# A change to a kernel

A Trainium2 kernel in raw Bass. Each change is traced through the code before it is run; then its result is given, and at the end why.

## The inputs

From the reference program:

~~~python
kernel_name = 'mk_flamingo_gated_d1_seqx_r8_f01f62'
~~~

The reference program's inputs, by name, type and shape:

~~~text
x: float32 [4, 256, 256]
fside_BxS2xS2_0: float32 [4, 256, 256]
ctx_1024: float32 [4, 256, 128]
g_xattn: float32 [1]
g_ffn: float32 [1]
L0_ffn_expert_wealth: float32 [8]
L0_ffn_conf_W: float32 [8, 256]
L0_ffn_conf_b: float32 [8]
L0_ffn_base_gate: float32 [256, 896]
L0_ffn_base_up: float32 [256, 896]
L0_ffn_base_down: float32 [896, 256]
L0_ffn_gate_A: float32 [8, 256, 64]
L0_ffn_gate_B: float32 [8, 64, 896]
L0_ffn_up_A: float32 [8, 256, 64]
L0_ffn_up_B: float32 [8, 64, 896]
L0_ffn_down_A: float32 [8, 896, 64]
L0_ffn_down_B: float32 [8, 64, 256]
~~~

## The kernel

This version passes the check below. Parts that the changes do not touch are left out, as marked.

~~~python
from contextlib import ExitStack
import concourse.bass as bass
from concourse import mybir
ALU = mybir.AluOpType
ACT = mybir.ActivationFunctionType
F32 = mybir.dt.float32
F32R = mybir.dt.float32r
I32 = mybir.dt.int32
U32 = mybir.dt.uint32
BF16 = mybir.dt.bfloat16
AX_X = mybir.AxisListType.X
P = 128
EPS = 1e-6
LN_EPS = 1e-5
QMAX = 127.0
ROUND = 1.5 * 2.0 ** 23
BIG = 3.0e38
GE = 2
def pair_tiles(pairs, groups):
    return (pairs + groups * (P - 1)) // P
def products_of(m):
    def split_product(outs, hi, lo, whi, wlo, first, last):
        n = len(outs)
        for i in range(n):
            m.matmul(outs[i], hi, whi[i], start=first, stop=False, skip_group_check=True)
        for i in range(n):
            m.matmul(outs[i], hi, wlo[i], start=False, stop=False, skip_group_check=True)
        for i in range(n):
            ins = m.matmul(outs[i], lo, whi[i], start=False, stop=last, skip_group_check=True)
        return ins
    return split_product
def build(nc, x, fside, ctxw, g_xattn, g_ffn, wealth, conf_W, conf_b,
          base_gate, base_up, base_down, gate_A, gate_B, up_A, up_B, down_A, down_B, xn, gun, yg, out):
    NB, S, H = x.shape
    I2 = ctxw.shape[2]
    E, _, R = gate_A.shape
    I = base_gate.shape[1]
    ER = E * R
    SCALING = 16.0 / 64.0
    TB = S // P
    NT = NB * TB
    HC, EC, IC = H // P, ER // P, I // P
    IH = I // 2
    K = 2
    NG = K * NT
    PAIRS = NG * P
    G = E // GE
    GR = GE * R
    PT = pair_tiles(PAIRS, G)
# ... lines 50 to 53 left out
    with stack:
        def sem(name):
            return stack.enter_context(nc.semaphore(name))
        def sb(name, shape, dt=F32, scope=stack):
            return scope.enter_context(nc.sbuf_tensor(name, shape, dt))
        def ps(name, shape, dt=F32, scope=stack):
            return scope.enter_context(nc.psum_tensor(name, shape, dt))
        xs_all = sb("x_resid", [P, NT, H])
        ident = sb("ident", [P, P])
# ... lines 63 to 76 left out
        share = sb("share", [P, K, NT])
# ... lines 78 to 82 left out
        with part1:
            def s1(name, shape, dt=F32):
                return sb(name, shape, dt, part1)
# ... lines 86 to 107 left out
            cWT_lo = s1("cWT_lo", [P, HC, E], F32R)
            rows = s1("rows", [P, 2, E])
            gin = s1("gin", [P, 2])
            bids = s1("bids", [P, NT, E])
            eq = s1("eq", [P, NT, E])
            pick = s1("pick", [P, K, NT, E])
            pickb = s1("pickb", [P, NG, G], BF16)
# ... lines 115 to 144 left out
                q1 = sb("q1", [P, 4, NB, H], F32, quant)
# ... lines 146 to 150 left out
                hq = sb("hq", [P, 2, TB, S], F32, quant)
# ... lines 152 to 154 left out
            with quant:
                sb("x2_rows", [P, 2, NB, H], F32, quant)
                x2T_hi = sb("x2T_hi", [P, NB, HC, S], F32R, quant)
                x2T_lo = sb("x2T_lo", [P, NB, HC, S], F32R, quant)
                brow = sb("brow", [P, 2, 2, I], F32, quant)
                atrow = sb("atrow", [P, NG, P], BF16, quant)
        part2 = ExitStack()
        with part2:
            def s2(name, shape, dt=F32):
                return sb(name, shape, dt, part2)
            Wd_hi = s2("Wd_hi", [P, IC, H + GR], F32R)
            Wd_lo = s2("Wd_lo", [P, IC, H + GR], F32R)
            xin = s2("xin", [P, H])
            xT_hi = s2("xT_hi", [P, HC, P], F32R)
            xT_lo = s2("xT_lo", [P, HC, P], F32R)
            xa = s2("xa", [P, 2, GE, R])
            xaT_hi = s2("xaT_hi", [P, 2, P], F32R)
            xaT_lo = s2("xaT_lo", [P, 2, P], F32R)
            gb = s2("gb", [P, I])
            hbuf = s2("hbuf", [P, I])
            hT_hi = s2("hT_hi", [P, IC, P], F32R)
            hT_lo = s2("hT_lo", [P, IC, P], F32R)
# ... lines 177 to 187 left out
        psum = ExitStack()
        with psum:
            A = [ps(f"bank{i}", [P, 512], F32, psum) for i in range(8)]
        psum = ExitStack()
        with psum:
            Ab = [ps(f"bankb{i}", [P, 1024], BF16, psum) for i in range(8)]
        psum = ExitStack()
# ... lines 195 to 212 left out
        s_diagw, s_wbc, s_wrow, s_mm1, s_deq1 = sem("s_diagw"), sem("s_wbc"), sem("s_wrow"), sem("s_mm1"), sem("s_deq1")
        s_sg, s_a = sem("s_sg"), sem("s_a")
        s_ratio2, s_sq2, s_srs2 = sem("s_ratio2"), sem("s_sq2"), sem("s_srs2")
        s_diag2, s_bc2, s_smooth2, s_am2, s_inv2 = sem("s_diag2"), sem("s_bc2"), sem("s_smooth2"), sem("s_am2"), sem("s_inv2")
        s_scaled2, s_clip2, s_q2i, s_q2Tp, s_q2T = sem("s_scaled2"), sem("s_clip2"), sem("s_q2i"), sem("s_q2Tp"), sem("s_q2T")
        s_diagc, s_cbc, s_crow, s_mm2, s_deq2, s_x1 = sem("s_diagc"), sem("s_cbc"), sem("s_crow"), sem("s_mm2"), sem("s_deq2"), sem("s_x1")
        s_gate = sem("s_gate")
        s_bg, s_bu, s_bgc, s_buc = sem("s_bg"), sem("s_bu"), sem("s_bgc"), sem("s_buc")
        d_bn = [sem("d_bn0"), sem("d_bn1")]
        s_stat2, s_var2, s_std2, s_rstd2, s_x2 = sem("s_stat2"), sem("s_var2"), sem("s_std2"), sem("s_rstd2"), sem("s_x2")
        s_x2Tp, s_x2hi, s_x2lo, s_cWTp, s_cWT, s_conf = sem("s_x2Tp"), sem("s_x2hi"), sem("s_x2lo"), sem("s_cWTp"), sem("s_cWT"), sem("s_conf")
        s_logit, s_sig, s_bids, s_route, s_dif, s_share = sem("s_logit"), sem("s_sig"), sem("s_bids"), sem("s_route"), sem("s_dif"), sem("s_share")
        s_zero = sem("s_zero")
        s_before, s_onesb, s_iota = sem("s_before"), sem("s_onesb"), sem("s_iota")
        s_before0 = sem("s_before0")
        s_pickb, s_rank, s_atrow, s_attrib, s_sorted, s_plan = (sem("s_pickb"), sem("s_rank"), sem("s_atrow"), sem("s_attrib"),
# ... lines 229 to 242 left out
        def view(n):
            return raw[:, n % 2, :]
        def add(moves, hi, lo, width):
            chunks.append((moves, hi, lo, width))
        for gu, w in enumerate((base_gate, base_up)):
            for c in range(HC):
                add([(view(len(chunks))[:, 0:I], w[c * P:(c + 1) * P, :])], Wbase_hi[:, gu, c, :], Wbase_lo[:, gu, c, :], I)
        CH_BASE = len(chunks)
# ... lines 251 to 255 left out
        CH_A = len(chunks)
# ... lines 257 to 260 left out
        CH_B = len(chunks)
# ... lines 262 to 266 left out
        CH_DA = len(chunks)
        add([(view(CH_DA).rearrange("p (g h) -> p g h", g=G), down_B.rearrange("(g a) r h -> (a r) g h", a=GE))],
            WdB_hi[:, :, :].rearrange("p g h -> p (g h)"), WdB_lo[:, :, :].rearrange("p g h -> p (g h)"), G * H)
        CH_1 = len(chunks)
# ... lines 271 to 275 left out
        NCH = len(chunks)
        landed = []
        for n in range(NCH):
            landed.append((landed[n - 2] if n >= 2 else 0) + 16 * len(chunks[n][0]))
        def results(b, k):
            g0 = (k * NT + TB * b) * P
            return yg[g0:g0 + TB * P, :].rearrange("(t p) h -> p t h", p=P)
        block = stack.enter_context(nc.Block())
# ... lines 284 to 303 left out
        def _(pool):
# ... lines 305 to 324 left out
            def split_lo(n):
                _, hi, lo, width = chunks[n]
                src = raw[:, n % 2, 0:width]
                if n >= CH_1:
                    src = src.rearrange("p (c h) -> p c h", h=H)
                pool.wait_ge(s_whi, n + 1)
                g.tensor_tensor(lo, src, hi, ALU.subtract).then_inc(s_wlo, 1)
            for n in range(CH_1):
                split_lo(n)
            def gather(j):
                if j:
                    pool.wait_ge(s_xT, j)
                g.indirect_dma_start(out=xin[:, :], out_offset=None, in_=xn,
                                     in_offset=bass.IndirectOffsetOnAxis(ap=tok[:, j:j + 1], axis=0)).then_inc(d_xin, 16)
            def gather_base(j):
                if j >= 2:
                    pool.wait_ge(s_gadd, j - 1)
                    pool.wait_ge(s_uadd, j - 1)
                g.indirect_dma_start(out=bin_[:, j % 2].rearrange("p a i -> p (a i)"), out_offset=None, in_=gun,
                                     in_offset=bass.IndirectOffsetOnAxis(ap=tok[:, j:j + 1], axis=0)).then_inc(d_bin[j % 2], 16)
            def scatter(j):
                pool.wait_ge(s_yc, j + 1)
                g.indirect_dma_start(out=yg, out_offset=bass.IndirectOffsetOnAxis(ap=dest[:, j:j + 1], axis=0),
                                     in_=yb[:, :], in_offset=None).then_inc(d_y, 16)
            pool.wait_ge(s_plan, 1)
            pool.wait_ge(d_xn, 16 * NB)
            gather(0)
            for i in range(2):
                pool.wait_ge(d_bn[i], 16 * NT // 2)
            gather_base(0)
            gather_base(1)
# ... lines 356 to 365 left out
        def _(act):
# ... lines 367 to 369 left out
            for b in range(NB):
                a.dma_start(q1[:, 2:4, b, :], wv[:, b]).then_inc(d_w[b], 16)
            for b in range(NB):
                a.dma_start(q2[:, b, 2:4, :], cv[:, b]).then_inc(d_c, 16)
# ... lines 374 to 378 left out
            def split_hi(count):
                for n in range(done[0], done[0] + count):
                    _, hi, _, width = chunks[n]
                    src = raw[:, n % 2, 0:width]
                    if n >= CH_1:
                        src = src.rearrange("p (c h) -> p c h", h=H)
                    act.wait_ge(d_raw[n % 2], landed[n])
                    a.copy(hi, src).then_inc(s_whi, 1)
                done[0] += count
# ... lines 388 to 394 left out
            for b in range(NB):
                for i in range(4):
                    act.wait_ge(s_inv1, b + 1)
                    a.activation(q1[:, i, b, :], q1[:, i, b, :], ACT.Copy, scale=inv1[:, b, i:i + 1]).then_inc(s_scaled, 1)
                split_hi(1)
                if b >= 1:
                    act.wait_ge(s_q1Tp, b)
                    if b >= 3:
                        act.wait_ge(s_mm1, b - 2)
                    a.copy(q1T[:, (b - 1) % 2].rearrange("p a c s -> p (a c s)"), Ab[(b - 1) % 2][:, :]).then_inc(s_q1T, 1)
                    act.wait_ge(s_wbc, b)
                    if b >= 3:
                        act.wait_ge(s_deq1, b - 2)
                    a.copy(wrow[:, (b - 1) % 2, :], A[2 + (b - 1) % 2][:, 0:S]).then_inc(s_wrow, 1)
            for b in (NB - 1,):
                act.wait_ge(s_q1Tp, b + 1)
                act.wait_ge(s_mm1, b - 1)
                a.copy(q1T[:, b % 2].rearrange("p a c s -> p (a c s)"), Ab[b % 2][:, :]).then_inc(s_q1T, 1)
                act.wait_ge(s_wbc, b + 1)
                act.wait_ge(s_deq1, b - 1)
                a.copy(wrow[:, b % 2, :], A[2 + b % 2][:, 0:S]).then_inc(s_wrow, 1)
            act.wait_ge(d_small, 80)
            a.activation(gates[:, :], gin[:, :], ACT.Tanh).then_inc(s_gate, 1)
            for b in range(NB):
                act.wait_ge(s_deq1, b + 1)
                a.activation(hq[:, b % 2, :, 0:I2], hq[:, b % 2, :, 0:I2], ACT.Silu).then_inc(s_sg, 1)
                split_hi(1)
            act.wait_ge(s_ratio2, 1)
            a.activation(s_rs2[:, 1], tmp4[:, :], ACT.Sqrt).then_inc(s_sq2, 1)
            split_hi(2)
            for b in range(NB):
                for i in range(4):
                    act.wait_ge(s_inv2, b + 1)
                    a.activation(q2[:, b, i, :], q2[:, b, i, :], ACT.Copy, scale=inv2[:, b, i:i + 1]).then_inc(s_scaled2, 1)
            for b in range(NB):
                act.wait_ge(s_q2Tp, b + 1)
                if b >= 2:
                    act.wait_ge(s_mm2, b - 1)
                a.copy(q2T[:, b % 2], Ab[b % 2][:, 0:2 * S].rearrange("p (a s) -> p a s", a=2)).then_inc(s_q2T, 1)
                act.wait_ge(s_cbc, b + 1)
                if b >= 2:
                    act.wait_ge(s_deq2, b - 1)
                a.copy(wrow[:, b % 2, :], A[2 + b % 2][:, 0:S]).then_inc(s_crow, 1)
            def x2_hi(b):
                act.wait_ge(s_x2Tp, b + 1)
                a.dma_start(xn[b * S:(b + 1) * S, :].rearrange("(t p) h -> p t h", p=P), q1[:, 0:2, b, :]).then_inc(d_xn, 16)
                a.copy(x2T_hi[:, b].rearrange("p c s -> p (c s)"), A[b][:, :]).then_inc(s_x2hi, 1)
            act.wait_ge(s_q2i, NB)
            for b in range(NB):
                act.wait_ge(s_var2, b + 1)
                a.activation(rstd2[:, TB * b:TB * (b + 1)], mv2[:, TB * b:TB * (b + 1), 1], ACT.Sqrt).then_inc(s_std2, 1)
                if b >= 1:
                    x2_hi(b - 1)
            x2_hi(NB - 1)
            act.wait_ge(s_logit, 1)
            a.activation(bids[:, :, :], bids[:, :, :], ACT.Sigmoid).then_inc(s_sig, 1)
            for t in range(NT):
                for gu, (made, copied, pp) in enumerate(((s_bg, s_bgc, pG), (s_bu, s_buc, pU))):
                    act.wait_ge(made, t + 1)
                    if t >= 2 and gu == 0:
                        act.wait_ge(d_bn[t % 2], 16 * (t // 2))
                    elif t == 0 and gu == 0:
                        act.wait_ge(s_x1, NB)
                    a.copy(brow[:, t % 2, gu].rearrange("p (a i) -> p a i", a=2), pp[:, :, 0:IH]).then_inc(copied, 1)
                act.wait_ge(s_bgc, t + 1)
                act.wait_ge(s_buc, t + 1)
                a.dma_start(gun[t * P:(t + 1) * P, :], brow[:, t % 2].rearrange("p a i -> p (a i)")).then_inc(d_bn[t % 2], 16)
                if t == 3:
                    act.wait_ge(s_dif, 1)
                    a.activation(share[:, 0, :], dif[:, :], ACT.Sigmoid).then_inc(s_share, 1)
                    a.activation(share[:, 1, :], dif[:, :], ACT.Sigmoid, scale=-1.0).then_inc(s_share, 1)
                split_hi(min(2, CH_1 - done[0]))
            split_hi(CH_1 - done[0])
            act.wait_ge(s_plan, 1)
            act.wait_ge(d_xn, 16 * NB)
            for i in range(2):
                act.wait_ge(d_bn[i], 16 * NT // 2)
            act.wait_ge(s_share, 3)
            def x_hi(j):
                act.wait_ge(s_xT, j + 1)
                if not (isinstance(j, int) and j == 0):
                    act.wait_ge(s_A, j)
                a.copy(xT_hi[:, :, :].rearrange("p c q -> p (c q)"), pX[:, 0:H]).then_inc(s_xhi, 1)
            def xa_hi(j, first=False):
                act.wait_ge(s_xaT, j + 1)
                if not first:
                    act.wait_ge(s_u, j)
                a.copy(xaT_hi[:, :, :].rearrange("p a q -> p (a q)"), pX[:, H:H + 2 * P]).then_inc(s_xahi, 1)
            def group(j):
                src = gid[0:1, j:j + 1] if isinstance(j, int) else gid[0:1, bass.ds(j, 1)]
                return act.value_load(src, min_val=0, max_val=G - 1)
            def down_A_group(j, i, g):
                if isinstance(j, int) and j == 0:
                    act.wait_ge(s_wlo, CH_DA)
                else:
                    act.wait_ge(s_down, j)
                to, w = ((Wd_hi, WdA_hi), (Wd_lo, WdA_lo))[i]
                a.copy(to[:, :, H:H + GR], w[:, :, bass.ds(g, 1), :].rearrange("p c a r -> p c (a r)")).then_inc(s_Wd, 1)
            def silu(j):
                act.wait_ge(s_gadd, j + 1)
                a.activation(gb[:, :], gb[:, :], ACT.Silu).then_inc(s_silu, 1)
            def h_hi(j, first=False):
                act.wait_ge(s_hT, j + 1)
                if not first:
                    act.wait_ge(s_down, j)
                a.copy(hT_hi[:, :, :].rearrange("p c q -> p (c q)"),
                       pT[:, :, :].rearrange("p a q -> p (a q)")[:, 0:I]).then_inc(s_hhi, 1)
            def z_hi(j, first=False):
                act.wait_ge(s_zT, j + 1)
                if not first:
                    act.wait_ge(s_y, j)
                a.copy(zT_hi[:, :], pX[:, 0:P]).then_inc(s_zhi, 1)
            def y_copy(j, first=False):
                act.wait_ge(s_y, j + 1)
                if not first:
                    act.wait_ge(d_y, 16 * j)
                a.copy(yb[:, :], pY[:, 0:H]).then_inc(s_yc, 1)
            def tile(j, back=True, back2=True, back3=True, last=False):
                if back:
                    g = group(j - 1)
                    h_hi(j - 1, not back2)
                    down_A_group(j - 1, 0, g)
                if back2:
                    z_hi(j - 2, not back3)
                if back:
                    down_A_group(j - 1, 1, g)
                if back2:
                    y_copy(j - 2, not back3)
                if not last:
                    x_hi(j + 1)
                silu(j)
                if not last:
                    xa_hi(j + 1)
            x_hi(0)
            split_hi(NCH - CH_1)
            xa_hi(0, first=True)
            tile(0, back=False, back2=False)
            tile(1, back2=False)
            tile(2, back3=False)
# ... lines 534 to 545 left out
        def _(dve):
# ... lines 547 to 549 left out
            def link(ins):
                ins.then_inc(s_chain, 1)
                chains[0] += 1
                dve.wait_ge(s_chain, chains[0])
# ... lines 554 to 587 left out
            def smooth(b):
                dve.wait_ge(s_bc, b + 1)
                for w in range(2):
                    dve.wait_ge(s_xn, NT) if w == 0 else dve.wait_ge(d_w[b], 16)
                    qv = q1[:, 2 * w:2 * w + 2, b, :]
                    v.tensor_tensor(qv, qv, A[b][:, w * H:(w + 1) * H].unsqueeze(1).to_broadcast([P, 2, H]),
                                    ALU.mult).then_inc(s_smooth, 1)
                dve.wait_ge(s_smooth, 2 * b + 2)
                v.tensor_reduce(am1[:, b, :], q1[:, :, b, :], AX_X, ALU.max, apply_absolute_value=True).then_inc(s_am1, 1)
                dve.wait_ge(s_am1, b + 1)
                scales(am1[:, b, :], inv1[:, b, :], sc1[:, b, :], s_inv1, b)
            def scales(am, inv, sc, s_inv, b):
                link(v.tensor_scalar(am, am, EPS, None, ALU.max))
                v.tensor_scalar(sc, am, 1.0 / QMAX, None, ALU.mult)
                link(v.reciprocal(inv, am))
                v.tensor_scalar(inv, inv, QMAX, None, ALU.mult).then_inc(s_inv, 1)
# ... lines 604 to 623 left out
            def deq1(b):
                dve.wait_ge(s_mm1, b + 1)
                dve.wait_ge(s_wrow, b + 1)
                if b >= 2:
                    dve.wait_ge(s_a, b - 1)
                for j in range(TB):
                    ins = v.scalar_tensor_tensor(out=hq[:, b % 2, j, :], in0=A[4 + b % 2][:, j * S:(j + 1) * S],
                                                 scalar=sc1[:, b, j:j + 1], in1=wrow[:, b % 2, :], op0=ALU.mult, op1=ALU.mult)
                ins.then_inc(s_deq1, 1)
            def a_mul(b):
                dve.wait_ge(s_sg, b + 1)
                v.tensor_tensor(q2[:, b, 0:2, :], hq[:, b % 2, :, 0:I2], hq[:, b % 2, :, I2:2 * I2], ALU.mult).then_inc(s_a, 1)
# ... lines 636 to 654 left out
            def smooth2(b):
                dve.wait_ge(s_bc2, b + 1)
                dve.wait_ge(d_c, 16 * NB)
                link(v.tensor_tensor(q2[:, b].rearrange("p (w j) q -> p w j q", w=2), q2[:, b].rearrange("p (w j) q -> p w j q", w=2),
                                     A[b][:, 0:2 * I2].rearrange("p (w q) -> p w q", w=2).unsqueeze(2).to_broadcast([P, 2, 2, I2]),
                                     ALU.mult))
                link(v.tensor_reduce(am2[:, b, :], q2[:, b], AX_X, ALU.max, apply_absolute_value=True))
                scales(am2[:, b, :], inv2[:, b, :], sc2[:, b, :], s_inv2, b)
# ... lines 663 to 674 left out
            for b in range(NB):
# ... lines 676 to 678 left out
                if b >= 2:
                    dve.wait_ge(s_q2Tp, b - 1)
                v.tensor_scalar(q2i[:, b % 2].rearrange("p i h -> p (i h)"), qf, QMAX, -QMAX, ALU.min, ALU.max).then_inc(s_q2i, 1)
                if b >= 1:
                    dve.wait_ge(s_cbc, b)
                v.tensor_tensor(diag[:, 0:2, :], ident[:, :].unsqueeze(1).to_broadcast([P, 2, P]),
                                sc2[:, b, 2:4].unsqueeze(2).to_broadcast([P, 2, P]), ALU.mult).then_inc(s_diagc, 1)
            def x1_norm(b):
                dve.wait_ge(s_std2, b + 1)
                rs = rstd2[:, TB * b:TB * (b + 1)]
                link(v.reciprocal(rs, rs))
                for t in range(TB * b, TB * (b + 1)):
                    v.tensor_scalar(q1[:, t % TB, t // TB, :], xs_all[:, t, :], mv2[:, t, 0:1], rstd2[:, t:t + 1],
                                    ALU.subtract, ALU.mult).then_inc(s_x2, 1)
            def x2_lo(b):
                dve.wait_ge(s_x2hi, b + 1)
                v.tensor_tensor(x2T_lo[:, b].rearrange("p c s -> p (c s)"), A[b][:, :],
                                x2T_hi[:, b].rearrange("p c s -> p (c s)"), ALU.subtract).then_inc(s_x2lo, 1)
            for b in range(NB):
                dve.wait_ge(s_mm2, b + 1)
                dve.wait_ge(s_crow, b + 1)
                for j in range(TB):
                    ins = v.scalar_tensor_tensor(out=hq[:, b % 2, j, :], in0=A[4 + b % 2][:, j * H:(j + 1) * H],
                                                 scalar=sc2g[:, b, j:j + 1], in1=wrow[:, b % 2, :], op0=ALU.mult, op1=ALU.mult)
                ins.then_inc(s_deq2, 1)
                dve.wait_ge(s_deq2, b + 1)
                xv_ = xs_all[:, 2 * b:2 * b + 2, :]
                v.tensor_tensor(xv_, xv_, hq[:, b % 2], ALU.add).then_inc(s_x1, 1)
                dve.wait_ge(s_x1, b + 1)
                for t in range(TB * b, TB * (b + 1)):
# ... lines 709 to 713 left out
                vs = mv2[:, TB * b:TB * (b + 1), 1]
                v.tensor_scalar(vs, vs, LN_EPS, None, ALU.add).then_inc(s_var2, 1)
                if b >= 1:
                    x1_norm(b - 1)
                if b >= 2:
                    x2_lo(b - 2)
                if b == 0:
                    dve.wait_ge(s_cWTp, 1)
                    pc = A[7][:, 0:HC * E].rearrange("p (c e) -> p c e", c=HC)
                    link(v.tensor_copy(cWT_hi[:, :, :], pc))
                    v.tensor_tensor(cWT_lo[:, :, :], pc, cWT_hi[:, :, :], ALU.subtract).then_inc(s_cWT, 1)
            x1_norm(NB - 1)
            x2_lo(NB - 2)
            x2_lo(NB - 1)
            def row(r):
                return rows[:, r, :].unsqueeze(1).to_broadcast([P, NT, E])
            def per_tile(ap):
                return ap.unsqueeze(2).to_broadcast([P, NT, E])
            dve.wait_ge(s_conf, 1)
            dve.wait_ge(d_small, 80)
            v.tensor_tensor(bids[:, :, :], A[6][:, 0:NT * E].rearrange("p (t e) -> p t e", t=NT), row(0), ALU.add).then_inc(s_logit, 1)
            dve.wait_ge(s_sig, 1)
            dve.wait_ge(s_down1, E)
            down_b = down[:, :].unsqueeze(1).to_broadcast([P, NT, E])
            link(v.tensor_tensor(bids[:, :, :], bids[:, :, :], row(1), ALU.mult))
            for k in range(K):
# ... lines 740 to 747 left out
                else:
                    v.tensor_tensor(dif[:, :], best[:, 0, :], best[:, 1, :], ALU.subtract).then_inc(s_dif, 1)
            pick_ = pick[:, :, :, :].rearrange("p k t (g a) -> p (k t) g a", a=GE)
            link(v.tensor_reduce(gp[:, :, :], pick_, AX_X, ALU.add))
# ... lines 752 to 759 left out
            CNT = NG * G
            def floor_of(out_, in_, plus):
                link(v.tensor_scalar(out_, in_, 1.0 / P, plus - 0.5 + 0.5 / P, ALU.mult, ALU.add))
                link(v.tensor_scalar(out_, out_, ROUND, ROUND, ALU.add, ALU.subtract))
# ... lines 764 to 799 left out
            v.tensor_scalar(tok[:, :], dest[:, :], NT * P - 1, None, ALU.bitwise_and).then_inc(s_plan, 1)
            dve.wait_ge(s_share, 2)
            v.tensor_scalar(share[:, :, :], share[:, :, :], gates[:, 1:2], None, ALU.mult).then_inc(s_share, 1)
            dve.wait_ge(s_plan, 1)
            dve.wait_ge(s_share, 3)
            dve.wait_ge(d_xn, 16 * NB)
            for i in range(2):
                dve.wait_ge(d_bn[i], 16 * NT // 2)
            def x_lo(j):
                dve.wait_ge(s_xhi, j + 1)
                v.tensor_tensor(xT_lo[:, :, :].rearrange("p c q -> p (c q)"), pX[:, 0:H],
                                xT_hi[:, :, :].rearrange("p c q -> p (c q)"), ALU.subtract).then_inc(s_xlo, 1)
            def mask_of(j, a):
                m_ = mask[:, j, :] if isinstance(j, int) else mask[:, bass.ds(j, 1), :].rearrange("p a e -> p (a e)")
                if a == 1:
                    return m_.unsqueeze(2).to_broadcast([P, GE, R])
                return m_.unsqueeze(1).unsqueeze(3).to_broadcast([P, a, GE, R])
            def xa_mask(j, first=False):
                dve.wait_ge(s_A, j + 1)
                if not first:
                    dve.wait_ge(s_xaT, j)
                v.tensor_tensor(xa[:, :, :, :], pX[:, H:2 * H].rearrange("p (a e r) -> p a e r", a=2, e=GE), mask_of(j, 2),
                                ALU.mult).then_inc(s_xac, 1)
            def z_mask(j, first=False):
                dve.wait_ge(s_down, j + 1)
                if not first:
                    dve.wait_ge(s_zT, j)
                v.tensor_tensor(zb[:, :, :], pY[:, H:H + GR].rearrange("p (e r) -> p e r", e=GE), mask_of(j, 1),
                                ALU.mult).then_inc(s_zc, 1)
            def xa_lo(j):
                dve.wait_ge(s_xahi, j + 1)
                v.tensor_tensor(xaT_lo[:, :, :].rearrange("p a q -> p (a q)"), pX[:, H:H + 2 * P],
                                xaT_hi[:, :, :].rearrange("p a q -> p (a q)"), ALU.subtract).then_inc(s_xalo, 1)
            def halves(ap):
                return ap.rearrange("p (a i) -> p a i", a=2)
            def g_add(j, slot, first=False):
                dve.wait_ge(s_g, j + 1)
                dve.wait_ge(d_bin[slot], 8 * j + (16, 8)[slot])
                if not first:
                    dve.wait_ge(s_h, j)
                v.tensor_tensor(halves(gb[:, :]), pG[:, :, 0:IH], halves(bin_[:, slot, 0, :]), ALU.add).then_inc(s_gadd, 1)
            def u_add(j, slot, first=False):
                dve.wait_ge(s_u, j + 1)
                if not first:
                    dve.wait_ge(s_hT, j)
                v.tensor_tensor(halves(hbuf[:, :]), pU[:, :, 0:IH], halves(bin_[:, slot, 1, :]), ALU.add).then_inc(s_uadd, 1)
            def h_mul(j):
                dve.wait_ge(s_silu, j + 1)
                dve.wait_ge(s_uadd, j + 1)
                v.tensor_tensor(hbuf[:, :], hbuf[:, :], gb[:, :], ALU.mult).then_inc(s_h, 1)
            def h_lo(j):
                dve.wait_ge(s_hhi, j + 1)
                v.tensor_tensor(hT_lo[:, :, :].rearrange("p c q -> p (c q)"),
                                pT[:, :, :].rearrange("p a q -> p (a q)")[:, 0:I],
                                hT_hi[:, :, :].rearrange("p c q -> p (c q)"), ALU.subtract).then_inc(s_hlo, 1)
            def z_lo(j):
                dve.wait_ge(s_zhi, j + 1)
                v.tensor_tensor(zT_lo[:, :], pX[:, 0:P], zT_hi[:, :], ALU.subtract).then_inc(s_zlo, 1)
            def tile(j, slot, back=True, back2=True, last=False):
                if back:
                    h_lo(j - 1)
                if back2:
                    z_lo(j - 2)
                g_add(j, slot, not back)
                u_add(j, slot, not back)
                if not last:
                    x_lo(j + 1)
                h_mul(j)
                if not last:
                    xa_mask(j + 1)
                if back:
                    z_mask(j - 1, not back2)
                if not last:
                    xa_lo(j + 1)
            x_lo(0)
            xa_mask(0, True)
            xa_lo(0)
            tile(0, 0, back=False, back2=False)
            tile(1, 1, back2=False)
            tile(2, 0)
            tile(3, 1)
# ... lines 881 to 888 left out
            for t in range(NT):
                dve.wait_ge(d_rows[t // TB], 16 * K)
                v.scalar_tensor_tensor(out=xs_all[:, t, :], in0=yr[:, 0, t, :], scalar=share[:, 0, t:t + 1], in1=xs_all[:, t, :],
                                       op0=ALU.mult, op1=ALU.add).then_inc(s_out1, 1)
                dve.wait_ge(s_out1, t + 1)
                v.scalar_tensor_tensor(out=xs_all[:, t, :], in0=yr[:, 1, t, :], scalar=share[:, 1, t:t + 1], in1=xs_all[:, t, :],
                                       op0=ALU.mult, op1=ALU.add).then_inc(s_outr, 1)
        @block.tensor
        def _(pe):
# ... lines 898 to 925 left out
            def products1(b):
                pe.wait_ge(s_q1T, b + 1)
                if b >= 2:
                    pe.wait_ge(s_deq1, b - 1)
                for j in range(TB):
                    for c in range(HC):
                        ins = m.matmul(A[4 + b % 2][:, j * S:(j + 1) * S], q1T[:, b % 2, 0, c, j * P:(j + 1) * P],
                                       q1T[:, b % 2, 1, c, :], start=(c == 0), stop=(c == HC - 1))
                ins.then_inc(s_mm1, 1)
# ... lines 935 to 966 left out
            def products2(b):
                pe.wait_ge(s_q2T, b + 1)
                if b >= 2:
                    pe.wait_ge(s_deq2, b - 1)
                for j in range(TB):
                    ins = m.matmul(A[4 + b % 2][:, j * H:(j + 1) * H], q2T[:, b % 2, 0, j * P:(j + 1) * P], q2T[:, b % 2, 1, :],
                                   start=True, stop=True)
                ins.then_inc(s_mm2, 1)
            for b in range(NB):
                pe.wait_ge(s_q2i, b + 1)
                if b >= 2:
                    pe.wait_ge(s_q2T, b - 1)
                for i in range(4):
                    ins = m.transpose(Ab[b % 2][:, i * P:(i + 1) * P], q2i[:, b % 2, i, :], identb[:, :])
                ins.then_inc(s_q2Tp, 1)
                pe.wait_ge(s_diagc, b + 1)
                if b >= 2:
                    pe.wait_ge(s_crow, b - 1)
                m.matmul(A[2 + b % 2][:, 0:S], ones[:, :], diag[:, 0:2, :].rearrange("p a q -> p (a q)"), start=True, stop=True).then_inc(s_cbc, 1)
                if b >= 1:
                    products2(b - 1)
            products2(NB - 1)
            split_product = products_of(m)
            def logits(b):
                pe.wait_ge(s_x2lo, b + 1)
                for t in range(TB * b, TB * (b + 1)):
                    for c in range(HC):
                        q = slice((t % TB) * P, (t % TB + 1) * P)
                        ins = split_product([A[6][:, t * E:(t + 1) * E]], x2T_hi[:, b, c, q], x2T_lo[:, b, c, q],
                                            [cWT_hi[:, c, :]], [cWT_lo[:, c, :]], c == 0, c == HC - 1)
                if b == NB - 1:
                    ins.then_inc(s_conf, 1)
            for b in range(NB):
                if b < 2:
                    pe.wait_ge(s_q2T, NB)
                else:
                    pe.wait_ge(s_crow, NB)
                pe.wait_ge(s_x2, TB * (b + 1))
                for c in range(HC):
                    for j in range(TB):
                        ins = m.transpose(A[b][:, c * S + j * P:c * S + (j + 1) * P], q1[:, j, b, c * P:(c + 1) * P], ident[:, :])
                ins.then_inc(s_x2Tp, 1)
                if b == 1:
                    pe.wait_ge(s_cWT, 1)
                if b >= 1:
                    logits(b - 1)
            logits(NB - 1)
            def base(t):
                b, q = t // TB, slice((t % TB) * P, (t % TB + 1) * P)
                for gu, (pp, made, copied) in enumerate(((pG, s_bg, s_bgc), (pU, s_bu, s_buc))):
                    if t >= 1:
                        pe.wait_ge(copied, t)
                    for c in range(HC):
                        if t == 0:
                            pe.wait_ge(s_wlo, gu * HC + c + 1)
                        ins = split_product([pp[:, i, 0:IH] for i in range(2)], x2T_hi[:, b, c, q], x2T_lo[:, b, c, q],
                                            [Wbase_hi[:, gu, c, i * IH:(i + 1) * IH] for i in range(2)],
                                            [Wbase_lo[:, gu, c, i * IH:(i + 1) * IH] for i in range(2)], c == 0, c == HC - 1)
                    ins.then_inc(made, 1)
            base(0)
            base(1)
            pe.wait_ge(s_pickb, 1)
            pe.wait_ge(s_before, 2)
            pe.wait_ge(s_onesb, 1)
            CNT = NG * G
# ... lines 1032 to 1043 left out
                ins = m.matmul(A[6][:, 0:4 * PT], atrow[:, g, :], attrib[:, g].rearrange("p a j -> p (a j)"),
                               start=(g == 0), stop=(g == NG - 1))
            ins.then_inc(s_sorted, 1)
            for t in range(4, NT):
                base(t)
            pe.wait_ge(s_plan, 1)
            pe.wait_ge(s_bgc, NT)
            pe.wait_ge(s_buc, NT)
            def group(j):
                src = gid[0:1, j:j + 1] if isinstance(j, int) else gid[0:1, bass.ds(j, 1)]
                return pe.value_load(src, min_val=0, max_val=G - 1)
            def x_T(j, first=False):
                pe.wait_ge(d_xin, 16 * (j + 1))
                for c in range(HC):
                    ins = m.transpose(pX[:, c * P:(c + 1) * P], xin[:, c * P:(c + 1) * P], ident[:, :])
                ins.then_inc(s_xT, 1)
            def project_A(j, e, first=False):
                pe.wait_ge(s_xlo, j + 1)
                for c in range(HC):
                    wsl = [w[:, c, :, bass.ds(e, 1), :].rearrange("p a g r -> p a (g r)") for w in (WA_hi, WA_lo)]
                    ins = split_product([pX[:, H:2 * H].rearrange("p (a r) -> p a r", a=2)], xT_hi[:, c, :], xT_lo[:, c, :],
                                        [wsl[0]], [wsl[1]], c == 0, c == HC - 1)
                ins.then_inc(s_A, 1)
            def xa_T(j):
                pe.wait_ge(s_xac, j + 1)
                for gu in range(2):
                    ins = m.transpose(pX[:, H + gu * P:H + (gu + 1) * P], xa[:, gu].rearrange("p e r -> p (e r)"), ident[:, :])
                ins.then_inc(s_xaT, 1)
            def expand_B(j, gu, e, first=False):
                if gu == 0:
                    pe.wait_ge(s_xalo, j + 1)
                if first:
                    pe.wait_ge(s_wlo, CH_B)
                else:
                    pe.wait_ge((s_gadd, s_uadd)[gu], j)
                pp = (pG, pU)[gu]
                wsl = [[w[:, gu, bass.ds(e, 1), i * IH:(i + 1) * IH].rearrange("p a w -> p (a w)") for i in range(2)] for w in (WB_hi, WB_lo)]
                split_product([pp[:, i, 0:IH] for i in range(2)], xaT_hi[:, gu, :], xaT_lo[:, gu, :],
                              wsl[0], wsl[1], True, True).then_inc((s_g, s_u)[gu], 1)
            def h_T(j, first=False):
                pe.wait_ge(s_h, j + 1)
                if not first:
                    pe.wait_ge(s_hlo, j)
                for c in range(IC):
                    ins = m.transpose(pT[:, c // 4, (c % 4) * P:(c % 4 + 1) * P], hbuf[:, c * P:(c + 1) * P], ident[:, :])
                ins.then_inc(s_hT, 1)
            def down_products(j, chunks_, first=False):
                if chunks_[0] == 0:
                    pe.wait_ge(s_hlo, j + 1)
                    pe.wait_ge(s_Wd, 2 * (j + 1))
                    if first:
                        pe.wait_ge(s_wlo, NCH)
                    else:
                        pe.wait_ge(s_yc, j)
                        pe.wait_ge(s_zc, j)
                for c in chunks_:
                    ins = split_product([pY[:, 0:H + GR]], hT_hi[:, c, :], hT_lo[:, c, :],
                                        [Wd_hi[:, c, :]], [Wd_lo[:, c, :]], c == 0, c == IC - 1)
                if c == IC - 1:
                    ins.then_inc(s_down, 1)
            def z_T(j):
                pe.wait_ge(s_zc, j + 1)
                m.transpose(pX[:, 0:P], zb[:, :, :].rearrange("p e r -> p (e r)"), ident[:, :]).then_inc(s_zT, 1)
            def down_B_products(j, e):
                pe.wait_ge(s_zlo, j + 1)
                wsl = [w[:, bass.ds(e, 1), :].rearrange("p a w -> p (a w)") for w in (WdB_hi, WdB_lo)]
                split_product([pY[:, 0:H]], zT_hi[:, :], zT_lo[:, :], [wsl[0]], [wsl[1]], False, True).then_inc(s_y, 1)
            def tile(j, back=True, back2=True, last=False):
                e = group(j)
                expand_B(j, 0, e, not back)
                if back2:
                    z_T(j - 2)
                expand_B(j, 1, e, not back)
                if back2:
                    down_B_products(j - 2, group(j - 2))
                if not last:
                    x_T(j + 1)
                if back:
                    down_products(j - 1, range(0, 3), not back2)
                if not last:
                    project_A(j + 1, group(j + 1))
                if back:
                    down_products(j - 1, range(3, IC - 1), not back2)
                if not last:
                    xa_T(j + 1)
                if back:
                    down_products(j - 1, range(IC - 1, IC), not back2)
                h_T(j, not back)
            x_T(0)
            pe.wait_ge(s_wlo, CH_A)
            project_A(0, group(0))
            xa_T(0)
            tile(0, back=False, back2=False)
            tile(1, back2=False)
            tile(2)
            tile(3)
# ... lines 1140 to 1148 left out
_INS = ['x', 'fside_BxS2xS2_0', 'ctx_1024', 'g_xattn', 'g_ffn', 'L0_ffn_expert_wealth', 'L0_ffn_conf_W', 'L0_ffn_conf_b',
        'L0_ffn_base_gate', 'L0_ffn_base_up', 'L0_ffn_base_down', 'L0_ffn_gate_A', 'L0_ffn_gate_B', 'L0_ffn_up_A',
        'L0_ffn_up_B', 'L0_ffn_down_A', 'L0_ffn_down_B']
def kernel(**inputs):
# ... lines 1153 to 1158 left out
    for name in _INS:
        a = _np.ascontiguousarray(inputs[name])
        arrays[f"in_{name}_dram"] = a
        args.append(nc.dram_tensor(f"in_{name}_dram", a.shape, _mybir.dt.from_np(a.dtype), kind="ExternalInput").ap())
# ... lines 1163 to 1165 left out
    for name, rows, cols in (("normed", tokens, shape[2]), ("base_products", tokens, 2 * inputs['L0_ffn_base_gate'].shape[1]),
                             ("results", pairs + 128 * tiles, shape[2])):
        args.append(nc.dram_tensor(name, [rows, cols], _mybir.dt.float32, kind="Internal").ap())
    args.append(nc.dram_tensor("out_0_dram", shape, _mybir.dt.from_np(_np.dtype('float32')), kind="ExternalOutput").ap())
# ... lines 1170 to 1173 left out
~~~

## The check

Each version is built for the chip and then run in the instruction-level simulator with its race detector on. The run must end, and the outputs must be finite and agree with the reference within bounds. A version can fail by a data race, a semaphore race, a deadlock, NaN or inf, wrong values, a read of memory that it has not written, or a refusal by the build. The simulator fills memory that was never written with NaN and refuses most reads of bytes that still belong to an earlier tile. The race detector takes semaphore waits and drains, with what follows from them, as order. Queue order serves between TensorE's matmuls and transposes, except in the row-tile case below; on another engine it does not order a compute instruction's write after an earlier compute instruction's read, whatever the distance. It also counts as data races, when nothing orders them, two engines on one PSUM bank and 32-partition quadrant, reads included; two matmuls from different row tiles of one tiling mode into one bank and quadrant; and two Pool instructions in which different Q7 cores both read or both write the same 16 partitions, the cores being counted from each operand's start partition. A wait on an engine's compute instruction covers its earlier compute instructions. Most reads of SBUF or PSUM bytes last written under another tensor's name are refused, padding included.

## Change 1, to the kernel above

~~~diff
--- before.py
+++ after.py
@@ -108,6 +108,7 @@
             cWT_lo = s1("cWT_lo", [P, HC, E], F32R)
             rows = s1("rows", [P, 2, E])
             gin = s1("gin", [P, 2])
+            warm = s1("warm", [P, 1])
             bids = s1("bids", [P, NT, E])
             eq = s1("eq", [P, NT, E])
             pick = s1("pick", [P, K, NT, E])
@@ -157,19 +158,22 @@
                 x2T_hi = sb("x2T_hi", [P, NB, HC, S], F32R, quant)
                 x2T_lo = sb("x2T_lo", [P, NB, HC, S], F32R, quant)
                 brow = sb("brow", [P, 2, 2, I], F32, quant)
+                early = ExitStack()
+                with early:
+                    confT = sb("confT", [E, NB, S], F32, early)
                 atrow = sb("atrow", [P, NG, P], BF16, quant)
         part2 = ExitStack()
         with part2:
             def s2(name, shape, dt=F32):
                 return sb(name, shape, dt, part2)
-            Wd_hi = s2("Wd_hi", [P, IC, H + GR], F32R)
-            Wd_lo = s2("Wd_lo", [P, IC, H + GR], F32R)
             xin = s2("xin", [P, H])
             xT_hi = s2("xT_hi", [P, HC, P], F32R)
             xT_lo = s2("xT_lo", [P, HC, P], F32R)
             xa = s2("xa", [P, 2, GE, R])
             xaT_hi = s2("xaT_hi", [P, 2, P], F32R)
             xaT_lo = s2("xaT_lo", [P, 2, P], F32R)
+            Wd_hi = s2("Wd_hi", [P, IC, H + GR], F32R)
+            Wd_lo = s2("Wd_lo", [P, IC, H + GR], F32R)
             gb = s2("gb", [P, I])
             hbuf = s2("hbuf", [P, I])
             hT_hi = s2("hT_hi", [P, IC, P], F32R)
@@ -188,6 +192,7 @@
         psum = ExitStack()
         with psum:
             A = [ps(f"bank{i}", [P, 512], F32, psum) for i in range(8)]
+        X2 = [A[7], A[4], A[5], A[7]]
         psum = ExitStack()
         with psum:
             Ab = [ps(f"bankb{i}", [P, 1024], BF16, psum) for i in range(8)]
@@ -220,9 +225,9 @@
         s_bg, s_bu, s_bgc, s_buc = sem("s_bg"), sem("s_bu"), sem("s_bgc"), sem("s_buc")
         d_bn = [sem("d_bn0"), sem("d_bn1")]
         s_stat2, s_var2, s_std2, s_rstd2, s_x2 = sem("s_stat2"), sem("s_var2"), sem("s_std2"), sem("s_rstd2"), sem("s_x2")
-        s_x2Tp, s_x2hi, s_x2lo, s_cWTp, s_cWT, s_conf = sem("s_x2Tp"), sem("s_x2hi"), sem("s_x2lo"), sem("s_cWTp"), sem("s_cWT"), sem("s_conf")
+        s_x2Tp, s_x2hi, s_x2lo, s_cWTp, s_cWT, s_confT, s_confTc, s_conf = sem("s_x2Tp"), sem("s_x2hi"), sem("s_x2lo"), sem("s_cWTp"), sem("s_cWT"), sem("s_confT"), sem("s_confTc"), sem("s_conf")
         s_logit, s_sig, s_bids, s_route, s_dif, s_share = sem("s_logit"), sem("s_sig"), sem("s_bids"), sem("s_route"), sem("s_dif"), sem("s_share")
-        s_zero = sem("s_zero")
+        s_zero, s_warm = sem("s_zero"), sem("s_warm")
         s_before, s_onesb, s_iota = sem("s_before"), sem("s_onesb"), sem("s_iota")
         s_before0 = sem("s_before0")
         s_pickb, s_rank, s_atrow, s_attrib, s_sorted, s_plan = (sem("s_pickb"), sem("s_rank"), sem("s_atrow"), sem("s_attrib"),
@@ -277,6 +282,7 @@
         landed = []
         for n in range(NCH):
             landed.append((landed[n - 2] if n >= 2 else 0) + 16 * len(chunks[n][0]))
+        PRE = NT - 2
         def results(b, k):
             g0 = (k * NT + TB * b) * P
             return yg[g0:g0 + TB * P, :].rearrange("(t p) h -> p t h", p=P)
@@ -348,6 +354,7 @@
                                      in_=yb[:, :], in_offset=None).then_inc(d_y, 16)
             pool.wait_ge(s_plan, 1)
             pool.wait_ge(d_xn, 16 * NB)
+            pool.wait_ge(s_share, 3)
             gather(0)
             for i in range(2):
                 pool.wait_ge(d_bn[i], 16 * NT // 2)
@@ -413,12 +420,12 @@
                 act.wait_ge(s_wbc, b + 1)
                 act.wait_ge(s_deq1, b - 1)
                 a.copy(wrow[:, b % 2, :], A[2 + b % 2][:, 0:S]).then_inc(s_wrow, 1)
+            a.activation(warm[:, :], ones[:, 0:1], ACT.Silu).then_inc(s_warm, 1)
+            for b in range(NB):
+                act.wait_ge(s_deq1, b + 1)
+                a.activation(hq[:, b % 2, :, 0:I2], hq[:, b % 2, :, 0:I2], ACT.Silu).then_inc(s_sg, 1)
             act.wait_ge(d_small, 80)
             a.activation(gates[:, :], gin[:, :], ACT.Tanh).then_inc(s_gate, 1)
-            for b in range(NB):
-                act.wait_ge(s_deq1, b + 1)
-                a.activation(hq[:, b % 2, :, 0:I2], hq[:, b % 2, :, 0:I2], ACT.Silu).then_inc(s_sg, 1)
-                split_hi(1)
             act.wait_ge(s_ratio2, 1)
             a.activation(s_rs2[:, 1], tmp4[:, :], ACT.Sqrt).then_inc(s_sq2, 1)
             split_hi(2)
@@ -435,20 +442,18 @@
                 if b >= 2:
                     act.wait_ge(s_deq2, b - 1)
                 a.copy(wrow[:, b % 2, :], A[2 + b % 2][:, 0:S]).then_inc(s_crow, 1)
+                split_hi(1)
             def x2_hi(b):
                 act.wait_ge(s_x2Tp, b + 1)
                 a.dma_start(xn[b * S:(b + 1) * S, :].rearrange("(t p) h -> p t h", p=P), q1[:, 0:2, b, :]).then_inc(d_xn, 16)
-                a.copy(x2T_hi[:, b].rearrange("p c s -> p (c s)"), A[b][:, :]).then_inc(s_x2hi, 1)
+                a.copy(x2T_hi[:, b].rearrange("p c s -> p (c s)"), X2[b][:, :]).then_inc(s_x2hi, 1)
             act.wait_ge(s_q2i, NB)
             for b in range(NB):
                 act.wait_ge(s_var2, b + 1)
                 a.activation(rstd2[:, TB * b:TB * (b + 1)], mv2[:, TB * b:TB * (b + 1), 1], ACT.Sqrt).then_inc(s_std2, 1)
                 if b >= 1:
                     x2_hi(b - 1)
-            x2_hi(NB - 1)
-            act.wait_ge(s_logit, 1)
-            a.activation(bids[:, :, :], bids[:, :, :], ACT.Sigmoid).then_inc(s_sig, 1)
-            for t in range(NT):
+            def base_out(t):
                 for gu, (made, copied, pp) in enumerate(((s_bg, s_bgc, pG), (s_bu, s_buc, pU))):
                     act.wait_ge(made, t + 1)
                     if t >= 2 and gu == 0:
@@ -459,16 +464,25 @@
                 act.wait_ge(s_bgc, t + 1)
                 act.wait_ge(s_buc, t + 1)
                 a.dma_start(gun[t * P:(t + 1) * P, :], brow[:, t % 2].rearrange("p a i -> p (a i)")).then_inc(d_bn[t % 2], 16)
-                if t == 3:
-                    act.wait_ge(s_dif, 1)
-                    a.activation(share[:, 0, :], dif[:, :], ACT.Sigmoid).then_inc(s_share, 1)
-                    a.activation(share[:, 1, :], dif[:, :], ACT.Sigmoid, scale=-1.0).then_inc(s_share, 1)
-                split_hi(min(2, CH_1 - done[0]))
+            base_out(0)
+            x2_hi(NB - 1)
+            for b in range(NB):
+                act.wait_ge(s_confT, b + 1)
+                a.copy(confT[:, b, :], A[6][0:E, (b % 2) * S:(b % 2 + 1) * S]).then_inc(s_confTc, 1)
+            act.wait_ge(s_logit, 1)
+            a.activation(bids[:, :, :], bids[:, :, :], ACT.Sigmoid).then_inc(s_sig, 1)
+            split_hi(1)
+            base_out(1)
+            split_hi(1)
+            base_out(2)
+            act.wait_ge(s_dif, 1)
+            a.activation(share[:, 0, :], dif[:, :], ACT.Sigmoid).then_inc(s_share, 1)
+            a.activation(share[:, 1, :], dif[:, :], ACT.Sigmoid, scale=-1.0).then_inc(s_share, 1)
             split_hi(CH_1 - done[0])
+            for t in range(3, PRE):
+                base_out(t)
             act.wait_ge(s_plan, 1)
             act.wait_ge(d_xn, 16 * NB)
-            for i in range(2):
-                act.wait_ge(d_bn[i], 16 * NT // 2)
             act.wait_ge(s_share, 3)
             def x_hi(j):
                 act.wait_ge(s_xT, j + 1)
@@ -526,8 +540,13 @@
                 if not last:
                     xa_hi(j + 1)
             x_hi(0)
+            base_out(PRE)
+            xa_hi(0, first=True)
+            for t in range(PRE + 1, NT):
+                base_out(t)
+            for i in range(2):
+                act.wait_ge(d_bn[i], 16 * NT // 2)
             split_hi(NCH - CH_1)
-            xa_hi(0, first=True)
             tile(0, back=False, back2=False)
             tile(1, back2=False)
             tile(2, back3=False)
@@ -692,7 +711,7 @@
                                     ALU.subtract, ALU.mult).then_inc(s_x2, 1)
             def x2_lo(b):
                 dve.wait_ge(s_x2hi, b + 1)
-                v.tensor_tensor(x2T_lo[:, b].rearrange("p c s -> p (c s)"), A[b][:, :],
+                v.tensor_tensor(x2T_lo[:, b].rearrange("p c s -> p (c s)"), X2[b][:, :],
                                 x2T_hi[:, b].rearrange("p c s -> p (c s)"), ALU.subtract).then_inc(s_x2lo, 1)
             for b in range(NB):
                 dve.wait_ge(s_mm2, b + 1)
@@ -731,7 +750,7 @@
                 return ap.unsqueeze(2).to_broadcast([P, NT, E])
             dve.wait_ge(s_conf, 1)
             dve.wait_ge(d_small, 80)
-            v.tensor_tensor(bids[:, :, :], A[6][:, 0:NT * E].rearrange("p (t e) -> p t e", t=NT), row(0), ALU.add).then_inc(s_logit, 1)
+            v.tensor_tensor(bids[:, :, :], A[5][:, 0:NT * E].rearrange("p (t e) -> p t e", t=NT), row(0), ALU.add).then_inc(s_logit, 1)
             dve.wait_ge(s_sig, 1)
             dve.wait_ge(s_down1, E)
             down_b = down[:, :].unsqueeze(1).to_broadcast([P, NT, E])
@@ -803,8 +822,6 @@
             dve.wait_ge(s_plan, 1)
             dve.wait_ge(s_share, 3)
             dve.wait_ge(d_xn, 16 * NB)
-            for i in range(2):
-                dve.wait_ge(d_bn[i], 16 * NT // 2)
             def x_lo(j):
                 dve.wait_ge(s_xhi, j + 1)
                 v.tensor_tensor(xT_lo[:, :, :].rearrange("p c q -> p (c q)"), pX[:, 0:H],
@@ -874,6 +891,8 @@
             x_lo(0)
             xa_mask(0, True)
             xa_lo(0)
+            for i in range(2):
+                dve.wait_ge(d_bn[i], 16 * NT // 2)
             tile(0, 0, back=False, back2=False)
             tile(1, 1, back2=False)
             tile(2, 0)
@@ -988,29 +1007,26 @@
             products2(NB - 1)
             split_product = products_of(m)
             def logits(b):
-                pe.wait_ge(s_x2lo, b + 1)
-                for t in range(TB * b, TB * (b + 1)):
-                    for c in range(HC):
-                        q = slice((t % TB) * P, (t % TB + 1) * P)
-                        ins = split_product([A[6][:, t * E:(t + 1) * E]], x2T_hi[:, b, c, q], x2T_lo[:, b, c, q],
-                                            [cWT_hi[:, c, :]], [cWT_lo[:, c, :]], c == 0, c == HC - 1)
-                if b == NB - 1:
-                    ins.then_inc(s_conf, 1)
-            for b in range(NB):
-                if b < 2:
-                    pe.wait_ge(s_q2T, NB)
+                if b >= 2:
+                    pe.wait_ge(s_confTc, b - 1)
                 else:
-                    pe.wait_ge(s_crow, NB)
+                    pe.wait_ge(s_cWT, 1)
+                for c in range(HC):
+                    ins = split_product([A[6][0:E, (b % 2) * S:(b % 2 + 1) * S]], cWT_hi[:, c, :], cWT_lo[:, c, :],
+                                        [x2T_hi[:, b, c, :]], [x2T_lo[:, b, c, :]], c == 0, c == HC - 1)
+                ins.then_inc(s_confT, 1)
+            def x2_T(b):
+                if b == 0:
+                    pe.wait_ge(s_cWT, 1)
+                elif b == 3:
+                    pe.wait_ge(s_x2lo, 1)
+                else:
+                    pe.wait_ge(s_deq2, NB - 2 + b)
                 pe.wait_ge(s_x2, TB * (b + 1))
                 for c in range(HC):
                     for j in range(TB):
-                        ins = m.transpose(A[b][:, c * S + j * P:c * S + (j + 1) * P], q1[:, j, b, c * P:(c + 1) * P], ident[:, :])
+                        ins = m.transpose(X2[b][:, c * S + j * P:c * S + (j + 1) * P], q1[:, j, b, c * P:(c + 1) * P], ident[:, :])
                 ins.then_inc(s_x2Tp, 1)
-                if b == 1:
-                    pe.wait_ge(s_cWT, 1)
-                if b >= 1:
-                    logits(b - 1)
-            logits(NB - 1)
             def base(t):
                 b, q = t // TB, slice((t % TB) * P, (t % TB + 1) * P)
                 for gu, (pp, made, copied) in enumerate(((pG, s_bg, s_bgc), (pU, s_bu, s_buc))):
@@ -1023,7 +1039,22 @@
                                             [Wbase_hi[:, gu, c, i * IH:(i + 1) * IH] for i in range(2)],
                                             [Wbase_lo[:, gu, c, i * IH:(i + 1) * IH] for i in range(2)], c == 0, c == HC - 1)
                     ins.then_inc(made, 1)
+            x2_T(0)
+            x2_T(1)
+            pe.wait_ge(s_q2T, NB)
+            pe.wait_ge(s_crow, NB)
+            pe.wait_ge(s_x2lo, 1)
             base(0)
+            x2_T(2)
+            x2_T(3)
+            for b in range(NB):
+                pe.wait_ge(s_x2lo, b + 1)
+                logits(b)
+            pe.wait_ge(s_confTc, NB)
+            for t in range(NT):
+                q = (t % TB) * P
+                ins = m.transpose(A[5][:, t * E:(t + 1) * E], confT[:, t // TB, q:q + P], ident[0:E, 0:E])
+            ins.then_inc(s_conf, 1)
             base(1)
             pe.wait_ge(s_pickb, 1)
             pe.wait_ge(s_before, 2)
@@ -1044,11 +1075,9 @@
                 ins = m.matmul(A[6][:, 0:4 * PT], atrow[:, g, :], attrib[:, g].rearrange("p a j -> p (a j)"),
                                start=(g == 0), stop=(g == NG - 1))
             ins.then_inc(s_sorted, 1)
-            for t in range(4, NT):
+            for t in range(4, PRE):
                 base(t)
             pe.wait_ge(s_plan, 1)
-            pe.wait_ge(s_bgc, NT)
-            pe.wait_ge(s_buc, NT)
             def group(j):
                 src = gid[0:1, j:j + 1] if isinstance(j, int) else gid[0:1, bass.ds(j, 1)]
                 return pe.value_load(src, min_val=0, max_val=G - 1)
@@ -1130,9 +1159,13 @@
                     down_products(j - 1, range(IC - 1, IC), not back2)
                 h_T(j, not back)
             x_T(0)
+            base(PRE)
             pe.wait_ge(s_wlo, CH_A)
             project_A(0, group(0))
+            base(PRE + 1)
             xa_T(0)
+            pe.wait_ge(s_bgc, NT)
+            pe.wait_ge(s_buc, NT)
             tile(0, back=False, back2=False)
             tile(1, back2=False)
             tile(2)
~~~

### Trace

1. Hunks in order.
- New SBUF tile `warm` [P,1] in part1.
- `confT` [E,NB,S] in a scope `early` that closes before `atrow`, so `atrow` starts on the bytes of `confT`.
- `Wd_hi`/`Wd_lo` move behind `xaT_lo`; `xin`, `xT_*`, `xa`, `xaT_*` now open part2.
- `X2 = [A[7], A[4], A[5], A[7]]`.
- New semaphores `s_confT`, `s_confTc`, `s_warm`; `PRE = NT - 2`.
- Pool: `s_share >= 3` before `gather(0)`.
- ACT: a Silu into `warm`; Tanh moves behind the Silu loop; `split_hi(1)` moves to the q2T loop; `x2_hi` reads `X2[b]`; `base_out(t)` is spread out; copies A[6] to `confT`; `d_bn` waits move later.
- DVE: `x2_lo` reads `X2[b]`; `bids` reads A[5]; `d_bn` waits move behind `xa_lo(0)`.
- PE: `logits` transposed into A[6][0:E]; `x2_T`; transposes of `confT` into A[5]; `base(PRE)`, `base(PRE+1)` interleaved with `x_T(0)`, `project_A(0)`, `xa_T(0)`.

2. Numbers. `X2` has four entries and `xs_all[:, 2*b:2*b+2]` gives TB=2, so NB=4, NT=8, PRE=6, S=256. A[b] holds HC·S=512, so HC=2, H=256. Partly left out: kernel (the banks behind pG, pU, pX, the part1 order, PE lines 1032 to 1043, the preambles).

3. `warm`. It reads `ones[:, 0:1]`, whose writer is not printed. ACT has passed `s_wbc >= NB`, a PE increment; the printed `s_cbc` matmul uses `ones` and the `s_wbc` matmul is left out. ACT's wait on PE's later work covers whatever PE waited for. `warm` has no reader. The preceding ACT copy writes `wrow`, other bytes.

4. Tanh move. `gates` is read by DVE at `gates[:, 1:2]` after `s_share >= 2`, raised by later ACT instructions, which covers Tanh. Can the `s_gate` wait cycle? Tanh now follows Silu b=3, which needs `s_deq1 >= 4`. `sc2g` is used only in the deq2 loop, far after; the `s_gate` wait itself is not printed.

5. Chunk count. Before the q2T loop ACT has split 4 chunks fewer than before the change, then splits 4 in the loop. `base(0)` needs `s_wlo >= 4` (gu=1, c=1), met by the first four. `split_hi(CH_1 - done[0])` completes the rest before `s_wlo >= CH_A` is needed.

6. X2 banks.
- b=0, A[7]: earlier content is the cWT transpose, read by DVE up to `s_cWT`; `pe.wait_ge(s_cWT, 1)` closes it.
- b=1, A[4]: wait `s_deq2 >= NB-2+1 = 3`; deq2 of batch 2 is the last reader of A[4+0]. Matches.
- b=2, A[5]: `s_deq2 >= 4`, batch 3, A[5]. Matches.
- b=3, A[7]: `s_x2lo >= 1`; `x2_lo(0)` follows `s_x2hi >= 1`, so both readers are done.
ACT and DVE on one bank: `x2_lo(b)` waits `s_x2hi >= b+1`. ACT's `x2_hi(3)` on A[7] follows `s_x2Tp >= 4`, hence `x2_lo(0)`.

7. Cycle search, middle phase. DVE loop: b=0 makes `s_cWT`; b=1 `x1_norm(0)` gives `s_x2=2`; b=2 `x2_lo(0)` needs `s_x2hi >= 1`, needing `s_x2Tp >= 1`. PE's `x2_T(0)` comes after `products2(3)`, which waits `s_deq2 >= 2` (made in DVE b=1) and `s_q2T >= 4`. ACT's q2T loop needs at most `s_deq2 >= 2`. `x2_hi(0)` follows Sqrt b=1, needing `s_var2 >= 2`. All reachable. ACT `base_out(0)` follows `x2_hi(2)`, needing `x2_T(2)`, which PE issues after `base(0)`; `base(0)` has no `copied` wait at t=0, so PE proceeds. `x2_T(3)` needs `s_x2 >= 8` from `x1_norm(3)`, needing Sqrt b=3, issued before `x2_hi(2)`. `logits(2)` needs `s_confTc >= 1`, after `x2_hi(3)`, after `base_out(0)`, whose `s_bg`, `s_bu` are already made. No cycle.

8. `base(0)` banks. It waits `s_q2T >= NB` (readers of Ab[0], Ab[1]) and `s_crow >= NB` (A[2], A[3]). This fits pG, pU on banks 0 to 3, which no longer carry x2; the definitions are left out.

9. `logits` on A[6]. Outputs: b=0 columns 0:256, b=1 columns 256:512, b=2 columns 0:256, b=3 columns 256:512, all on partitions 0:E of the single 512-column bank, so one quadrant. Do PE writes and ACT reads of this bank stay apart?
- ACT copy b=0: `act.wait_ge(s_confT, 1)`, reads A[6][0:E, 0:256].
- PE `logits(1)`: waits `s_x2lo >= 2` and, in the `else` branch, `s_cWT >= 1`. It writes A[6][0:E, 256:512].
Does `s_x2lo >= 2` imply the copy? `x2_lo(1)` follows `s_x2hi >= 2`, from `x2_hi(1)`, which ACT issues long before the confT loop. No. Does the copy wait for `logits(1)`? It waits only for value 1. So a PE write and an ACT read of bank 6, quadrant 0, are unordered in both directions. The Trainium skill, "PSUM — Partial Sum Buffer", states that two engines on one bank and quadrant collide even at disjoint columns, and the check counts this as a data race.
- `logits(2)` waits `s_confTc >= 1` only; copy b=1 (columns 256:512) is unordered with its write. `logits(3)` against copy b=2 repeats it.
The passing version had one PE phase on A[6] and one reader behind `s_conf`; the new interleave has no line separating them.

10. Values of `logits`. Products are cWT_hi·x_hi, cWT_hi·x_lo, cWT_lo·x_hi; each b has `start=True` at c=0 and finishes before the next group clears the bits. Output is E partitions by 256 fp32 columns, within one bank; operands are F32R on both sides.

11. Transposes into A[5]. A[5] readers are `x2_hi(2)` and `x2_lo(2)`; PE has waited `s_x2lo >= 4`. `confT` is complete by `s_confTc >= NB`. `ident[0:E, 0:E]` matches E input partitions. DVE reads after `s_conf >= 1`. Later reuse of A[5] and A[6] lies in lines left out.

12. `confT` under `atrow`. `atrow` is written in the DVE plan, after `s_conf >= 1`, so after PE's last read of `confT`. `confT` is written in full on 0:E before it is read. What lay under those bytes in the earlier quant scope cannot be formed from the printed lines.

13. Tail. `xin`, `xT_*`, `xa` are now written while `base(6)`, `base(7)` still use `x2T_*`, `brow`, `Wbase_*`. The reordering places them at the start of part2; the part1 tensors there are left out, with `s_share >= 3` as the new guard. PE `base(6)` waits `s_bgc >= 6`, from `base_out(5)`, issued before `s_plan`. `base(7)` waits `copied >= 7`, from `base_out(6)` after `x_hi(0)`. `xa_hi(0)` needs `xa_T(0)`, after `base(7)`; `base_out(7)` follows. Pool's `d_bn` waits, 64 each, are met by four DMAs per parity. `split_hi(NCH - CH_1)` now follows the `d_bn` waits, so the `Wd` writes follow all base work.

14. Weighing. No build refusal or cycle shows in the printed lines. The conflict in step 9 is structural: no wait orders ACT's copy b=0 and `logits(1)` on bank 6, quadrant 0, on any schedule, and it arises before the tail aliasing of step 13, which is only possible. The forecast is a data race on PSUM bank A[6].

Verdict before the run: it fails with a data race (chance of passing: 7 in 100).

### Result

The version failed with a data race.

~~~text
PsumBankConflict: PSUM bank conflict (core 0): Activation READ(bank6) and the earlier PE WRITE(bank6) both use PSUM bank 6, partitions 0-31, and nothing orders them: the earlier instruction is PE instruction #190 and engine Activation is only synchronized with PE instructions through #184.
Prior Instruction I-1940 :  PE Matmult out=[dt.float32@bank6_set+256:[[512, 8], [1, 256]]] in=[dt.float32r@x2T_hi_set+768:[[2048, 128], [1, 256]], dt.float32r@cWT_lo_set+8:[[16, 128], [1, 8]]] start_tensor_calc=False stop_tensor_calc=True tile_size=(128, 32) tile_position=(0, 0)  update:S[s_confT]++1
Current Instruction I-631 : ACT TensorCopy wait:S[s_confT]>=1 out=[dt.float32@confT_set:[[1024, 8], [1, 256]]] in=[dt.float32@bank6_set:[[512, 8], [1, 256]]]  update:S[s_confTc]++1
Prior Instruction Traceback:
  File 
~~~

## Trying a fix

Step 9 found this: the ACT copy of batch 0 reads bank6 columns 0:256 after `s_confT` reaches 1, while `logits(1)`, PE instruction #190 writing `bank6_set+256`, has no wait on that copy. Disjoint columns do not separate them; each later batch must wait for the preceding copy.

~~~diff
--- before.py
+++ after.py
@@ -1008,6 +1008,6 @@
             split_product = products_of(m)
             def logits(b):
-                if b >= 2:
-                    pe.wait_ge(s_confTc, b - 1)
+                if b >= 1:
+                    pe.wait_ge(s_confTc, b)
                 else:
                     pe.wait_ge(s_cWT, 1)
~~~

Each `logits(b)` after the first now starts behind copy b-1, and copy b waits for `logits(b)`, so bank 6 alternates strictly. No cycle appears: copy 0 needs `x2_hi(3)` and `base_out(0)`, whose PE work is issued before the logits. The remaining risk is a second fault in left-out aliases under `confT`, `xin` or `xa`, or in later bank reuse. The printed waits make passing more likely than not. Chance of passing: 76 in 100.

The patched version passed the check.

The run confirms that ordering `logits(b)` behind copy b-1 clears the conflict and that nothing behind it failed; the patched version was not run on a chip. It cures the fault and gives up the overlap of copy b-1 with `logits(b)`. "Must wait for the preceding copy" is true only while both halves share a bank and quadrant: A[4], free once `s_x2lo >= 2` if pG and pU (definitions left out) do not lie on it, could hold the odd batches (not run).

## Why change 1 failed

The deciding rule, from the Trainium skill ("PSUM — Partial Sum Buffer"): two engines on one bank and 32-partition quadrant at the same time collide even at disjoint columns. In the original kernel the reader of the logits in A[6] waited on `s_conf`, raised after the last product.

On a chip an overlap would raise `PSUM_COLLISION` and likely corrupt the copied logits (not run).

The trace in hindsight. Step 9 decided it, and the run bears it out. One clause of step 11 is false: not all later reuse of A[6] is left out, since `m.matmul(A[6][:, 0:4 * PT], ...)` is printed, and it follows `pe.wait_ge(s_confTc, NB)`. By the same line, "one PE phase on A[6]" in step 9 holds for the logits only. The repeats that step 9 listed, `logits(2)` against copy 1 and `logits(3)` against copy 2, go away with the same wait. Steps 3, 4, 8, 12 and 13 rested partly on left-out lines: the writer of `ones`, the `s_gate` wait, the banks of pG and pU, the bytes under `confT` and the writer of `atrow`, and the part2 aliasing. The patched version keeps those lines unchanged, so the check finds no fault in them; that holds for the simulator only.

To carry over. When a change double-buffers a PSUM result between TensorE and a reading engine, check that the two slots lie in different banks or quadrants, or that waits order each write against the reads of the other slot; column halves of one bank with a wait that lags by two trips leave the write of trip b+1 unordered with the read of trip b.
